# A change to a kernel

A Trainium2 kernel in raw Bass. Each change is traced through the code before it is run; then its result is given, and at the end why.

## The inputs

From the reference program:

~~~python
kernel_name = 'mk_vit_tower_d1_tok_img4096_r4_4be77d'
~~~

The reference program's inputs, by name, type and shape:

~~~text
x: float32 [64, 64, 64, 2]
L0_tok_A_abslog: float32 [64, 64]
L0_tok_A_phase: float32 [64, 64]
L0_attn_Wqkv: float32 [1024, 1088]
L0_attn_Wo: float32 [1024, 1024]
L0_ffn_A_w: float32 [512, 1024]
L0_ffn_B_w: float32 [1024, 512]
L0_ffn_Wq_w: float32 [16, 1024]
L0_ffn_keys: float32 [64, 16]
~~~

## The kernel

This version passes the check below. Parts that the changes do not touch are left out, as marked.

~~~python
import math
from contextlib import ExitStack
import numpy as np
import concourse.bass as bass
from concourse import mybir
F32 = mybir.dt.float32
F16 = mybir.dt.float16
I32 = mybir.dt.int32
ALU = mybir.AluOpType
ACT = mybir.ActivationFunctionType
AX = mybir.AxisListType.X
RMAX = bass.bass_isa.ReduceOp.max
P = 128
BATCH, SEQ, HID = 64, 64, 1024
MODES = 64
HEADS, DH = 32, 32
NE, RANK, TOPK, RDIM = 64, 8, 16, 16
BOT = NE * RANK
KT = HID // P
ZT = BOT // P
WO_PARTS = 4
TILES = BATCH * SEQ // P
EPS = 1e-5
SOFT_SCALE = DH ** -0.5
FFN_SCALE = 32 / TOPK
HALF = 512
NQ, NA, NB = 4, 16, 16
TK = NA + NB + NQ
HC = 4
CHUNKS = SEQ // HC
A_COLS, Q_COLS, B_COLS = slice(0, NA), slice(NA, NA + NQ), slice(NA + NQ, TK)
ROUND = 12582912.0
ROUND_13 = 1536.0
TWO_PI_HI = 6.28125
TWO_PI_LO = 2 * math.pi - TWO_PI_HI
TURN = 6.283185
TAKEN = -3.0e38
FIRST, LAST = -1, TILES + 1
STEADY = (3, TILES - 2)
def has(part, i):
    lo, hi = {"next": (-1, TILES - 2), "attn": (0, TILES - 1), "proj": (1, TILES), "ffn": (2, TILES + 1)}[part]
    return lo <= i <= hi
BANKS = {
    "turn": [("x2_0", "ffn"), ("x2_1", "ffn"), ("qT_0", "attn"), ("qT_1", "attn"),
             ("zT", "ffn"), ("x1_0", "next"), ("x1_1", "next")],
    "wide0": [("q_0", "attn"), ("z", "ffn"), ("f_1", "ffn"), ("o_1", "proj")],
    "wide1": [("q_1", "attn"), ("f_0", "ffn"), ("o_0", "proj")],
    "small": [("kv", "attn"), ("kT", "attn"), ("r", "ffn")],
    "sc0": [("s_0", "attn"), ("p_0", "attn"), ("a_0", "attn")],
    "sc1": [("s_1", "attn"), ("p_1", "attn"), ("a_1", "attn")],
    "sc2": [("s_2", "attn"), ("p_2", "attn")],
    "sc3": [("s_3", "attn"), ("p_3", "attn")],
}
BANK_OF = {user: bank for bank, users in BANKS.items() for user, _ in users}
def uses_before(user, i):
    users = BANKS[BANK_OF[user]]
    at = [u for u, _ in users].index(user)
    if not isinstance(i, int):
        return (i - STEADY[0]) * len(users) + uses_before(user, STEADY[0])
    return (sum(has(part, j) for j in range(FIRST, i) for _, part in users)
            + sum(has(part, i) for _, part in users[:at]))
def wait(eng, sem, value):
    if isinstance(value, int) and value <= 0:
        return
    eng.wait_ge(sem, value)
def steps(eng, body):
    for i in range(FIRST, STEADY[0]):
        body(i, lambda part, i=i: has(part, i))
    with eng.Fori(STEADY[0], STEADY[1]) as i:
        body(i, lambda part: True)
    for i in range(STEADY[1], LAST + 1):
        body(i, lambda part, i=i: has(part, i))
def vit_layer(nc, x, abslog, phase, wqkv, wo, aw, bw, wq, keys,
              ident_c, alibi_c, times_c, out):
    ctx = ExitStack()
    with ctx:
        def sb(name, shape, dt=F32):
            return ctx.enter_context(nc.sbuf_tensor(name, shape, dt))
        def sem(name):
            return ctx.enter_context(nc.semaphore(name))
        h_dram = nc.dram_tensor("h_rows", [BATCH * SEQ, HID], F32, kind="Internal").ap()
        QKV = HID + 2 * DH
        wqkv_s = sb("wqkv_s", [P, 2, KT, QKV], F16)
        wa_s = sb("wa_s", [P, 2, KT, BOT], F16)
        wr_s = sb("wr_s", [P, 2, KT, NE], F16)
        wb_s = sb("wb_s", [P, 2, ZT, HID], F16)
        wo_s = sb("wo_s", [P, 2, KT, HID], F16)
        stage = sb("stage", [P, KT * QKV])
        stage_a = wb_s[:, :, :, :].rearrange("p s k n -> p (s k n)").bitcast(F32)
        ident = sb("ident", [P, P])
        scales = sb("scales", [P, 5, 8])
        consts = sb("consts", [P, 8])
        keys_s = sb("keys_s", [P, RDIM])
        keysT_s = sb("keysT_s", [RDIM, NE])
        wq_s = sb("wq_s", [RDIM, HID])
        RW, QW, AW, OW, BW = range(5)
        ARENA = 17600
        arena = sb("arena", [P, ARENA])
        top = [0]
        def take(cols, dt=F32, rows=P):
            at = top[0]
            n = cols if dt == F32 else (cols + 1) // 2
            top[0] += n
            assert top[0] <= ARENA, top[0]
            v = arena[0:rows, at:at + n]
            return v if dt == F32 else v.bitcast(dt)
        al_s, ph_s = take(MODES, rows=SEQ), take(MODES, rows=SEQ)
        xin = [take(HC * 2 * MODES, rows=BATCH) for _ in range(2)]
# ... lines 109 to 112 left out
        quarter = take(2)
        vtab = [take(SEQ * TK).rearrange("p (h k) -> p h k", k=TK) for _ in range(2)]
        gtab = [take(SEQ * NQ).rearrange("p (h q) -> p h q", q=NQ) for _ in range(2)]
        RW_ = NA * NB
        DW_ = NQ * BATCH
        at_parts = top[0]
        r_full, d_full = ([take(HC * RW_) for _ in range(2)] for _ in range(2))
        r_term, d_term = take(HC * RW_), take(HC * DW_)
        krow = [take(HC * HALF) for _ in range(2)]
        top[0] = at_parts
        turn, turn_abs, etab = (take(SEQ * TK).rearrange("p (h k) -> p h k", k=TK) for _ in range(3))
        top[0] = 0
        h_in = take(HID)
        h_res = take(HID)
        h_mid = take(HID)
        h_out = take(HID)
        xn1, xn2 = h_in, take(HID)
        x1T = take(2 * HID, F16).rearrange("p (s k t) -> p s k t", s=2, k=KT)
        x2T = take(2 * HID, F16).rearrange("p (s k t) -> p s k t", s=2, k=KT)
        attT = take(2 * HID, F16).rearrange("p (s k t) -> p s k t", s=2, k=KT)
        zT = take(2 * BOT, F16).rearrange("p (s k t) -> p s k t", s=2, k=ZT)
        q_then_p = take(HEADS * SEQ)
        q_row = q_then_p[:, 0:HID]
        qT = q_then_p[:, HID:2 * HID].bitcast(F16).rearrange("p (s g t) -> p s g t", s=2, g=KT)
        pT = q_then_p.rearrange("p (u t) -> p u t", t=P)
        k_rep = take(4 * DH)
        k_blk = take(2 * 2 * 4 * SEQ, F16).rearrange("p (s b j k) -> p s b j k", s=2, b=2, j=4)
        v_blk = take(2 * 2 * DH).rearrange("p (b m) -> p b m", b=2)
        probs = take(HEADS * SEQ)
        alibi = take(HEADS * SEQ)
        smax, ssum, srec = take(HEADS), take(HEADS), take(HEADS)
# ... lines 144 to 151 left out
        ps = ctx.enter_context(nc.psum_tensor("ps", [P, 8, HALF], F32))
# ... lines 153 to 155 left out
        passed = sem("passed")
        const_in = sem("const_in")
        tab_in = sem("tab_in")
        x_in = [sem(f"x_in{n}") for n in range(2)]
# ... lines 160 to 164 left out
        exponent_ready = sem("exponent_ready")
# ... lines 166 to 191 left out
        keys_Ts = sem("keys_Ts")
        blocks_zero = sem("blocks_zero")
        alibi_in = sem("alibi_in")
        h_loaded = sem("h_loaded")
        hres_loaded = sem("hres_loaded")
        out_stored = sem("out_stored")
        stats1, stats2 = sem("stats1"), sem("stats2")
        mv_ready = [sem("mean_var1"), sem("mean_var2")]
        rsd = [sem("rstd_steps1"), sem("rstd_steps2")]
        xn1_ready, xn2_ready = sem("xn1_ready"), sem("xn2_ready")
        hi_done = sem("hi_done")
        keys_copied = sem("keys_copied")
        keys_hi = sem("keys_hi")
        max_ready = sem("max_ready")
        shifted = sem("shifted")
        exps_done = sem("exps_done")
        sums = sem("sums")
        probs_ready = sem("probs_ready")
        route = sem("route")
        route_exp = sem("route_exp")
        PREPS = [(AW, g, 0) for g in range(KT)] + [(BW, g, part) for g in range(ZT) for part in range(HID // HALF)]
        def ffn_weight(w):
            if w == AW:
                return stage_a.rearrange("p (m k) -> p m k", m=ZT), wa_s
            return stage[:, 0:ZT * HID].rearrange("p (m k) -> p m k", m=KT), wb_s
        HI = [("x2_0", "ffn"), ("x2_1", "ffn"), ("qT_0", "attn"), ("qT_1", "attn"), ("zT", "ffn"), ("x1_0", "next"), ("x1_1", "next"),
              ("a_0", "attn"), ("a_1", "attn")]
        def hi_after(user, i):
            at = [u for u, _ in HI].index(user)
            if not isinstance(i, int):
                return (i - STEADY[0]) * len(HI) + hi_after(user, STEADY[0])
            return (sum(has(part, j) for j in range(FIRST, i) for _, part in HI)
                    + sum(has(part, i) for _, part in HI[:at + 1]))
        def filled(eng, user, i):
            wait(eng, full[BANK_OF[user]], uses_before(user, i) + 1)
        def emptied(eng, user, i):
            wait(eng, free[BANK_OF[user]], uses_before(user, i) + 1)
        def take_bank(eng, user, i):
            wait(eng, free[BANK_OF[user]], uses_before(user, i))
        def phase1_over(eng):
            eng.wait_ge(krow_ready, SEQ)
            for b in range(2):
                eng.wait_ge(k_stored[b], 64 * CHUNKS // 2)
        def apart(eng):
            eng.sem_inc(passed)
        block = ctx.enter_context(nc.Block())
        @block.sync
        def _(sp):
            for dst, src in ((ident[:, :], ident_c), (al_s, abslog), (ph_s, phase)):
                sp.dma_start(dst, src).then_inc(const_in, 16)
            sp.dma_start(times, times_c).then_inc(tab_in, 16)
            sp.dma_start(keys_s[0:NE, :], keys).then_inc(const_in, 16)
            sp.dma_start(wq_s[:, :], wq).then_inc(const_in, 16)
            x_v = x.rearrange("c h n t -> c (h n t)")
            def load_x(n, buf):
                w = HC * 2 * MODES
                sp.dma_start(xin[buf], x_v[:, bass.ds(n * w, w)]).then_inc(x_in[buf], 16)
            load_x(0, 0)
            load_x(1, 1)
            sp.dma_start(stage[:, :].rearrange("p (k n) -> p k n", k=KT),
                         wqkv.rearrange("(k p) n -> p k n", p=P)).then_inc(wqkv_in, 16)
            sp.dma_start(stage_a.rearrange("p (m k) -> p m k", m=ZT),
                         aw.rearrange("(m p) k -> p m k", p=P)).then_inc(a_in, 16)
            def next_x(n, b):
                wait(sp, xT_ready, n + 1)
                load_x(n + 2, b)
            k_v = h_dram.rearrange("(c h) (qh ql r) -> ql c h qh r", h=SEQ, ql=2, r=RW_)
            def store_k(n, b):
                wait(sp, krow_ready, HC * (n + 1))
                src = krow[b].rearrange("p (h q r) -> p h q r", h=HC, q=2)
                for ql in range(2):
                    for qh in range(2):
                        sp.dma_start(k_v[ql, :, bass.ds(n * HC, HC), qh, :],
                                     src[ql * BATCH:(ql + 1) * BATCH, :, qh, :]).then_inc(k_stored[b], 16)
            next_x(0, 0)
            for n in range(1, 6):
                next_x(n, n % 2)
                store_k(n - 1, (n - 1) % 2)
            with sp.Fori(3, 3 + KT // 2) as j:
                for b in range(2):
                    n = 2 * j + b
                    next_x(n, b)
                    store_k(n - 1, 1 - b)
                    wait(sp, wqkv_lo, n - 5)
                    sp.dma_start(stage[:, bass.ds((n - 6) * HID, HID)],
                                 wo[bass.ds((n - 6) * P, P), :]).then_inc(wo_in, 16)
            for n in range(6 + KT, CHUNKS):
                store_k(n - 1, (n - 1) % 2)
            store_k(CHUNKS - 1, 1)
            phase1_over(sp)
            def load(dst, tile, done):
                sp.dma_start(dst, h_dram[bass.ds(tile * P, P), :]).then_inc(done, 16)
            load(h_in, 0, h_loaded)
            sp.dma_start(alibi, alibi_c).then_inc(alibi_in, 16)
            def step(i, on):
                if isinstance(i, int) and i == 0:
                    sp.wait_ge(wo_lo, WO_PARTS // 2)
                    sp.dma_start(stage[:, 0:ZT * HID].rearrange("p (m k) -> p m k", m=KT),
                                 bw.rearrange("(m p) k -> p m k", p=P)).then_inc(b_in, 16)
                if on("next"):
                    if not isinstance(i, int) or i + 2 < TILES:
                        filled(sp, "x1_1", i)
                        load(h_in, i + 2, h_loaded)
                if on("ffn"):
                    emptied(sp, "f_0", i)
                    apart(sp)
                    emptied(sp, "f_1", i)
                    sp.dma_start(out[bass.ds((i - 2) * P, P), :], h_out).then_inc(out_stored, 16)
                if on("attn"):
                    if on("proj"):
                        emptied(sp, "o_0", i)
                        apart(sp)
                        emptied(sp, "o_1", i)
                    load(h_res, i, hres_loaded)
            steps(sp, step)
            sp.wait_ge(out_stored, 16 * TILES)
        @block.tensor
        def _(pe):
            eye = ident[:, :]
            pe.wait_ge(const_in, 16 * 5)
            for src, at in ((al_s, 0), (ph_s, 1)):
                for half in range(2):
                    mm = pe.matmul(ps[half * 64:half * 64 + 64, at, 0:SEQ], src, ident[0:SEQ, 0:SEQ],
                                   start=True, stop=True)
            mm.then_inc(poles_T, 1)
            pe.matmul(ps[0:RDIM, 2, 0:NE], keys_s[0:NE, :], ident[0:NE, 0:NE],
                      start=True, stop=True).then_inc(keys_T, 1)
            pe.wait_ge(keys_Ts, 1)
# ... lines 320 to 324 left out
            def chunk_turn(n, j, b):
                pe.wait_ge(x_in[b], 16 * (j + 1))
                wait(pe, d_parts_ready, n - 1)
                apart(pe)
                v = xin[b].rearrange("c (h n t) -> c h t n", h=HC, t=2)
                for t in range(2):
                    for h in range(HC):
                        for half in range(2):
                            mm = pe.matmul(ps[half * 64:half * 64 + 64, b, (t * HC + h) * 64:(t * HC + h + 1) * 64],
                                           v[:, h, t, :], ident[0:BATCH, 0:BATCH], start=True, stop=True)
                mm.then_inc(xT_ready, 1)
            def chunk_contract(n, b):
                wait(pe, r_ready, n + 1)
                wait(pe, d_ready, n + 1)
                for h in range(HC):
                    wait(pe, krow_ready, HC * (n - 1) + h + 1)
                    for q in range(2):
                        mm = pe.matmul(ps[:, 4 + h, q * RW_:(q + 1) * RW_],
                                       d_full[b][:, h * DW_ + q * P:h * DW_ + (q + 1) * P],
                                       r_full[b][:, h * RW_:(h + 1) * RW_], start=True, stop=True)
                    mm.then_inc(k_ready, 1)
# ... lines 346 to 358 left out
            def prepare(n):
                w, g, part = PREPS[n]
                src, _ = ffn_weight(w)
                if n in (0, KT):
                    pe.wait_ge(wscale, w + 1)
                if KT <= n < KT + 4:
                    take_bank(pe, f"s_{n % 4}", 1)
                wait(pe, prep_free, n - 3)
                for m in range(4):
                    mm = pe.transpose(bank[f"sc{n % 4}"][:, m * P:(m + 1) * P],
                                      src[:, 4 * part + m, g * P:(g + 1) * P], eye)
                mm.then_inc(prep_full, 1)
# ... lines 371 to 373 left out
            PASSES = ((0, 0), (0, 1), (1, 0))
            def product(dst, xt, w, ktiles, cols):
                return product_part(dst, xt, w, ktiles, cols, 0, ktiles)
            def product_part(dst, xt, w, ktiles, cols, k0, k1):
                for k in range(k0, k1):
                    for n, (s, ws) in enumerate(PASSES):
                        mm = pe.matmul(dst, xt[:, s, k, :], w[:, ws, k, cols],
                                       start=(k == 0 and n == 0), stop=(k == ktiles - 1 and n == 2))
                return mm
            def fill(user, i, mm):
                mm.then_inc(full[BANK_OF[user]], 1)
            def turn(user, i, src, k0, nk):
                take_bank(pe, user, i)
                for k in range(nk):
                    mm = pe.transpose(bank[BANK_OF[user]][:, k * P:(k + 1) * P],
                                      src[:, (k0 + k) * P:(k0 + k + 1) * P], eye)
                fill(user, i, mm)
            def step(i, on):
                if isinstance(i, int) and i == 0:
                    pe.wait_ge(wqkv_lo, KT)
                    pe.wait_ge(router_lo, 1)
                    pe.wait_ge(blocks_zero, 1)
                preparing = isinstance(i, int) and i == 1
                if on("attn"):
                    emptied(pe, "x1_1", i - 1)
                    take_bank(pe, "kv", i)
                    fill("kv", i, product(bank["small"][:, 0:2 * DH], x1T, wqkv_s, KT, slice(HID, QKV)))
                if on("attn"):
                    take_bank(pe, "q_0", i)
                    for k in range(KT):
                        mm = product_part(bank["wide0"], x1T, wqkv_s, KT, slice(0, HALF), k, k + 1)
                        if k == KT - 1:
                            fill("q_0", i, mm)
                        if preparing and k % 2:
                            prepare(KT + k // 2)
                    wait(pe, keys_copied, i + 1)
                    turn("kT", i, k_rep, 0, 1)
                if on("ffn"):
                    wait(pe, xn2_ready, i - 1)
                    turn("x2_0", i, xn2, 0, 4)
                if on("attn"):
                    take_bank(pe, "q_1", i)
                    product_part(bank["wide1"], x1T, wqkv_s, KT, slice(HALF, HID), 0, 4)
                    if preparing:
                        for n in (4, 5):
                            prepare(KT + n)
                if on("ffn"):
                    turn("x2_1", i, xn2, 4, 4)
                if on("attn"):
                    fill("q_1", i, product_part(bank["wide1"], x1T, wqkv_s, KT, slice(HALF, HID), 4, KT))
                if preparing:
                    for n in (6, 7):
                        prepare(KT + n)
                    pe.wait_ge(prep_free, len(PREPS))
                if on("ffn"):
                    emptied(pe, "x2_1", i)
                    take_bank(pe, "r", i)
                    fill("r", i, product(bank["small"][:, 0:NE], x2T, wr_s, KT, slice(0, NE)))
                    take_bank(pe, "z", i)
                    product_part(bank["wide0"], x2T, wa_s, KT, slice(0, BOT), 0, 2)
                if on("attn"):
                    emptied(pe, "q_0", i)
                    turn("qT_0", i, q_row, 0, 4)
                if on("ffn"):
                    product_part(bank["wide0"], x2T, wa_s, KT, slice(0, BOT), 2, 6)
                if on("attn"):
                    emptied(pe, "q_1", i)
                    turn("qT_1", i, q_row, 4, 4)
                if on("ffn"):
                    fill("z", i, product_part(bank["wide0"], x2T, wa_s, KT, slice(0, BOT), 6, KT))
                def scores(n):
                    take_bank(pe, f"s_{n}", i)
                    emptied(pe, f"qT_{n // 2}", i)
                    if n == 0:
                        emptied(pe, "kT", i)
                    for g in range(2):
                        for b in range(2):
# ... lines 451 to 456 left out
                if on("attn"):
                    scores(0)
                    scores(1)
                if on("ffn"):
                    emptied(pe, "z", i)
                    turn("zT", i, zg, 0, ZT)
                if on("attn"):
                    scores(2)
                    scores(3)
                if on("ffn"):
                    emptied(pe, "zT", i)
                    take_bank(pe, "f_0", i)
                    product_part(bank["wide1"], zT, wb_s, ZT, slice(0, HALF), 0, 2)
                if on("next"):
                    wait(pe, xn1_ready, i + 2)
                    turn("x1_0", i, xn1, 0, 4)
                if on("ffn"):
                    fill("f_0", i, product_part(bank["wide1"], zT, wb_s, ZT, slice(0, HALF), 2, ZT))
                    take_bank(pe, "f_1", i)
                    product_part(bank["wide0"], zT, wb_s, ZT, slice(HALF, HID), 0, 2)
                if on("next"):
                    turn("x1_1", i, xn1, 4, 4)
                if on("ffn"):
                    fill("f_1", i, product_part(bank["wide0"], zT, wb_s, ZT, slice(HALF, HID), 2, ZT))
                if on("proj"):
                    if isinstance(i, int) and i == 1:
                        pe.wait_ge(wo_lo, WO_PARTS)
                    emptied(pe, "a_1", i - 1)
                    take_bank(pe, "o_0", i)
                    fill("o_0", i, product(bank["wide1"], attT, wo_s, KT, slice(0, HALF)))
                    take_bank(pe, "o_1", i)
                    fill("o_1", i, product(bank["wide0"], attT, wo_s, KT, slice(HALF, HID)))
                if on("attn"):
# ... lines 490 to 496 left out
                    for u in range(4):
                        emptied(pe, f"p_{u}", i)
                        if u == 0:
                            emptied(pe, "kv", i)
                        att = bank[f"sc{u // 2}"].rearrange("p (c b t) -> p c b t", c=4, b=2)
                        for b in range(2):
# ... lines 503 to 510 left out
        def _(act):
            cp = ACT.Copy
            act.wait_ge(keys_T, 1)
            act.activation(keysT_s[:, :], ps[0:RDIM, 2, 0:NE], cp).then_inc(keys_Ts, 1)
            act.wait_ge(exponent_ready, 1)
            act.activation(etab, etab, ACT.Exp).then_inc(exp_done, 1)
# ... lines 517 to 532 left out
            def chunk(n, j, b):
                if not isinstance(j, int) or j > 0:
                    act.wait_ge(k_stored[b], 64 * j)
                for h in range(HC):
                    wait(act, k_ready, HC * n + h + 1)
                    act.activation(krow[b][:, h * HALF:(h + 1) * HALF], ps[:, 4 + h, :], cp).then_inc(krow_ready, 1)
            for b in range(2):
                chunk(b, 0, b)
# ... lines 541 to 550 left out
            def prepare(n):
                w, g, part = PREPS[n]
                act.wait_ge(prep_full, n + 1)
                act.activation(ffn_weight(w)[1][:, 0, g, part * HALF:(part + 1) * HALF], bank[f"sc{n % 4}"], cp,
                               scale=scales[:, w, 4:5]).then_inc(prep_hi, 1)
            def split_wo(m):
                n = KT // WO_PARTS
                act.activation(wo_s[:, 0, m * n:(m + 1) * n, :],
                               stage[:, m * n * HID:(m + 1) * n * HID].rearrange("p (k n) -> p k n", n=HID), cp,
                               scale=scales[:, OW, 4:5]).then_inc(wo_hi, 1)
            act.wait_ge(wscale, AW + 1)
            for n in range(KT):
                prepare(n)
            phase1_over(act)
            def hi(user, i, dst):
                filled(act, user, i)
                act.activation(dst, bank[BANK_OF[user]], cp).then_inc(hi_done, 1)
            def evac(user, i, dst):
                filled(act, user, i)
                act.activation(dst, bank[BANK_OF[user]], cp).then_inc(free[BANK_OF[user]], 1)
            def halves(t, k0, nk):
                return t[:, 0, k0:k0 + nk, :].rearrange("p k t -> p (k t)")
            def step(i, on):
                preparing = isinstance(i, int) and i == 1
                if on("attn"):
                    filled(act, "kv", i)
                    act.activation(k_rep.rearrange("p (j d) -> p j d", j=4),
                                   bank["small"][:, 0:DH].unsqueeze(1).broadcast_to([P, 4, DH]),
                                   cp).then_inc(keys_copied, 1)
                    for b in range(2):
                        for m in range(2):
                            ins = act.activation(v_blk[m * 64:(m + 1) * 64, b, m * DH:(m + 1) * DH],
                                                 bank["small"][b * 64:(b + 1) * 64, DH:2 * DH], cp)
                    ins.then_inc(free["small"], 1)
                    if preparing:
                        for n in range(4):
                            prepare(KT + n)
                    if isinstance(i, int) and i == 0:
                        act.wait_ge(wscale, OW + 1)
                        split_wo(0)
                    evac("q_0", i, q_row[:, 0:HALF])
                    filled(act, "kT", i)
                    for j in range(4):
                        rows = slice(j * 32, j * 32 + 32)
                        ins = act.activation(k_blk[rows, 0, :, j, :],
                                             bank["small"][rows, 0:P].rearrange("p (b k) -> p b k", b=2), cp)
                    ins.then_inc(keys_hi, 1)
                    if isinstance(i, int) and i == 0:
                        split_wo(1)
                if on("ffn"):
                    hi("x2_0", i, halves(x2T, 0, 4))
                    hi("x2_1", i, halves(x2T, 4, 4))
                if on("attn"):
                    if preparing:
                        for n in range(4, 8):
                            prepare(KT + n)
                    evac("q_1", i, q_row[:, HALF:HID])
                    hi("qT_0", i, halves(qT, 0, 4))
                if on("ffn"):
                    wait(act, route, 8 * (i - 2) + 6)
                    act.activation(r_exp, r_exp, ACT.Exp).then_inc(route_exp, 1)
                if on("attn"):
                    hi("qT_1", i, halves(qT, 4, 4))
                    if isinstance(i, int) and i == 0:
                        split_wo(2)
                if on("ffn"):
                    filled(act, "zT", i)
                    act.activation(halves(zT, 0, ZT), bank["turn"], cp).then_inc(hi_done, 1)
                if on("next"):
                    hi("x1_0", i, halves(x1T, 0, 4))
                    hi("x1_1", i, halves(x1T, 4, 4))
                if on("attn"):
                    for n in range(2):
                        wait(act, shifted, 2 * i + n + 1)
                        v = probs[:, n * 1024:(n + 1) * 1024]
                        act.activation(v, v, ACT.Exp).then_inc(exps_done, 1)
                    if isinstance(i, int) and i == 0:
                        split_wo(3)
                    for u in range(4):
                        evac(f"p_{u}", i, pT[:, 4 * u:4 * u + 4, :].rearrange("p u t -> p (u t)"))
                    for u in range(2):
                        hi(f"a_{u}", i, halves(attT, 4 * u, 4))
            steps(act, step)
        @block.gpsimd
        def _(pool):
            def link(ins, n):
                ins.then_inc(pool_steps, 1)
                pool.wait_ge(pool_steps, n)
# ... lines 639 to 645 left out
            def scale_of_all(w):
                pool.wait_ge(wmax, w + 1)
                pool.partition_all_reduce(scales[:, w, 1:2], scales[:, w, 0:1], P, RMAX).then_inc(wmax_all, 1)
# ... lines 649 to 666 left out
            def chunk(n, b):
                wait(pool, r_parts_ready, n + 1)
                pool.tensor_tensor(r_full[b], r_full[b], r_term, ALU.add).then_inc(r_ready, 1)
                wait(pool, d_parts_ready, n + 1)
                pool.tensor_tensor(d_full[b], d_full[b], d_term, ALU.add).then_inc(d_ready, 1)
# ... lines 672 to 699 left out
            def step(i, on):
                if on("next"):
                    rstd(0, i + 1)
                if isinstance(i, int) and i == -1:
                    scale_of_all(OW)
                if on("proj"):
                    rstd(1, i - 1)
                if isinstance(i, int) and i == 0:
                    scale_of_all(BW)
            steps(pool, step)
        @block.vector
        def _(dve):
            cnt = [0]
            def link(ins):
                cnt[0] += 1
                ins.then_inc(dve_steps, 1)
                dve.wait_ge(dve_steps, cnt[0])
            def wrap(dst, src, n_):
                link(dve.tensor_scalar(n_, src, 1 / (2 * math.pi), ROUND, ALU.mult, ALU.add))
                link(dve.tensor_scalar(n_, n_, ROUND, None, ALU.subtract))
                link(dve.scalar_tensor_tensor(dst, n_, -TWO_PI_HI, src, ALU.mult, ALU.add))
                link(dve.scalar_tensor_tensor(dst, n_, -TWO_PI_LO, dst, ALU.mult, ALU.add))
# ... lines 722 to 746 left out
            link(dve.tensor_scalar(turn_abs, turn, ROUND, ROUND, ALU.add, ALU.subtract))
            dve.tensor_tensor(turn, turn, turn_abs, ALU.subtract).then_inc(turn_ready, 1)
            dve.wait_ge(turn_ready, 1)
            dve.tensor_scalar(turn_abs.bitcast(I32), turn.bitcast(I32), 0x7FFFFFFF, None,
                              ALU.bitwise_and).then_inc(turn_ready, 1)
            def weight_max(w, view):
                dve.tensor_reduce(scales[:, w, 0:1], view, AX, ALU.max, apply_absolute_value=True).then_inc(wmax, 1)
            def weight_scale(w):
                dve.wait_ge(wmax_all, w + 1)
                link(dve.tensor_scalar(scales[:, w, 1:2], scales[:, w, 1:2], 1e-30, None, ALU.max))
                link(dve.tensor_scalar(scales[:, w, 2:3].bitcast(I32), scales[:, w, 1:2].bitcast(I32),
                                       0x7F800000, None, ALU.bitwise_and))
                link(dve.reciprocal(scales[:, w, 3:4], scales[:, w, 2:3]))
                link(dve.tensor_scalar(scales[:, w, 5:6], scales[:, w, 2:3], 0.125, None, ALU.mult))
                dve.tensor_scalar(scales[:, w, 4:5], scales[:, w, 3:4], 8.0, None, ALU.mult).then_inc(wscale, 1)
                dve.wait_ge(wscale, w + 1)
# ... lines 763 to 784 left out
            dve.tensor_tensor(gtab[0], gtab[0], tmp[0], ALU.add).then_inc(tabs_ready, 1)
            dve.tensor_tensor(gtab[1], gtab[1], tmp[1], ALU.subtract).then_inc(tabs_ready, 1)
            dve.wait_ge(tabs_ready, 2)
            dve.wait_ge(router_hi, 1)
            dve.scalar_tensor_tensor(wr_s[:, 1, :, :].rearrange("p k e -> p (k e)"), ps[:, 3, :], scales[:, RW, 4:5],
                                     wr_s[:, 0, :, :].rearrange("p k e -> p (k e)"),
                                     ALU.mult, ALU.subtract).then_inc(router_lo, 1)
            def chunk(n, b):
                hs = bass.ds(n * HC, HC)
                def r_product(dst, v):
                    alpha = vtab[v][:, hs, A_COLS].unsqueeze(3).broadcast_to([P, HC, NA, NB])
                    beta = vtab[v][:, hs, B_COLS].unsqueeze(2).broadcast_to([P, HC, NA, NB])
                    return dve.tensor_tensor(dst.rearrange("p (h a b) -> p h a b", h=HC, a=NA), alpha, beta, ALU.mult)
                def d_product(dst, v):
                    xs = ps[:, b, v * HC * 64:(v + 1) * HC * 64].rearrange("p (h c) -> p h c", h=HC)
                    return dve.tensor_tensor(dst.rearrange("p (h q c) -> p h q c", h=HC, q=NQ),
                                             xs.unsqueeze(2).broadcast_to([P, HC, NQ, BATCH]),
                                             gtab[v][:, hs, :].unsqueeze(3).broadcast_to([P, HC, NQ, BATCH]), ALU.mult)
# ... lines 803 to 818 left out
            with dve.Fori(2, 2 + KT // 2) as j:
                for b in range(2):
# ... lines 821 to 823 left out
                    dve.scalar_tensor_tensor(
                        wqkv_s[:, 1, k, :], stage[:, :].rearrange("p (k n) -> p k n", k=KT)[:, k, :],
                        scales[:, QW, 4:5], wqkv_s[:, 0, k, :], ALU.mult, ALU.subtract).then_inc(wqkv_lo, 1)
            with dve.Fori(2 + KT // 2, CHUNKS // 2) as j:
                for b in range(2):
# ... lines 829 to 837 left out
            def prepare(n):
                w, g, part = PREPS[n]
                cols, dst = slice(part * HALF, (part + 1) * HALF), ffn_weight(w)[1]
                dve.wait_ge(prep_hi, n + 1)
                dve.scalar_tensor_tensor(dst[:, 1, g, cols], bank[f"sc{n % 4}"], scales[:, w, 4:5],
                                         dst[:, 0, g, cols], ALU.mult, ALU.subtract).then_inc(prep_free, 1)
            for n in range(KT):
                prepare(n)
            link(dve.scalar_tensor_tensor(c_score, inv[QW], SOFT_SCALE, inv[QW], ALU.mult, ALU.mult))
            phase1_over(dve)
            def lo(user, i, t, k0, nk):
                wait(dve, hi_done, hi_after(user, i))
                dve.tensor_tensor(t[:, 1, k0:k0 + nk, :].rearrange("p k t -> p (k t)"), bank[BANK_OF[user]],
                                  t[:, 0, k0:k0 + nk, :].rearrange("p k t -> p (k t)"),
                                  ALU.subtract).then_inc(free[BANK_OF[user]], 1)
            def norm_stats(l, src, n):
                for k in range(2):
                    dve.bn_stats(bn[:, l, 6 * k:6 * k + 6], src[:, k * HALF:(k + 1) * HALF]).then_inc(stats1, 1)
                wait(dve, stats1, 2 * (n + 1))
                apart(dve)
                dve.bn_aggr(mv[:, l, :], bn[:, l, :]).then_inc(mv_ready[l], 1)
            def normalise(l, src, dst, n, done):
                wait(dve, rsd[l], 6 * (n + 1))
                dve.tensor_scalar(dst, src, mv[:, l, 0:1], rs[:, l, 5:6], ALU.subtract, ALU.mult).then_inc(done, 1)
            def split_wo(m):
                n = KT // WO_PARTS
                cols = slice(m * n * HID, (m + 1) * n * HID)
                dve.wait_ge(wo_hi, m + 1)
                dve.scalar_tensor_tensor(wo_s[:, 1, m * n:(m + 1) * n, :].rearrange("p k n -> p (k n)"),
                                         stage[:, cols], scales[:, OW, 4:5],
                                         wo_s[:, 0, m * n:(m + 1) * n, :].rearrange("p k n -> p (k n)"),
                                         ALU.mult, ALU.subtract).then_inc(wo_lo, 1)
            def step(i, on):
                if on("next"):
                    wait(dve, h_loaded, 16 * (i + 2))
                    norm_stats(0, h_in, i + 1)
                if on("attn"):
                    wait(dve, keys_hi, i + 1)
                    for j in range(4):
                        rows = slice(j * 32, j * 32 + 32)
                        ins = dve.tensor_tensor(k_blk[rows, 1, :, j, :],
                                                bank["small"][rows, 0:P].rearrange("p (b k) -> p b k", b=2),
                                                k_blk[rows, 0, :, j, :], ALU.subtract)
                    ins.then_inc(free["small"], 1)
                if on("ffn"):
                    lo("x2_0", i, x2T, 0, 4)
                    lo("x2_1", i, x2T, 4, 4)
                if on("next"):
                    normalise(0, h_in, xn1, i + 1, xn1_ready)
                if isinstance(i, int) and i == 0:
                    split_wo(0)
                if isinstance(i, int) and i == 1:
                    for n in range(KT, len(PREPS)):
                        prepare(n)
                if on("ffn"):
                    t = i - 2
                    filled(dve, "r", i)
                    base = 8 * t
                    dve.tensor_scalar(r_sc, bank["small"][:, 0:NE], inv[RW], None, ALU.mult).then_inc(free["small"], 1)
                    emptied(dve, "r", i)
                    apart(dve)
                    dve.max(m8a, r_sc).then_inc(route, 1)
                    wait(dve, route, base + 1)
                    apart(dve)
                    dve.match_replace(r_w1, m8a, r_sc, TAKEN).then_inc(route, 1)
                    wait(dve, route, base + 2)
                    apart(dve)
                    dve.max(m8b, r_w1).then_inc(route, 1)
                    wait(dve, route, base + 3)
                    apart(dve)
                    dve.match_replace(r_w2, m8b, r_w1, TAKEN).then_inc(route, 1)
                    wait(dve, route, base + 4)
                    dve.tensor_scalar(r_sel, r_w2, TAKEN, None, ALU.is_equal).then_inc(route, 1)
                    dve.tensor_scalar(r_exp, r_sc, m8a[:, 0:1], None, ALU.subtract).then_inc(route, 1)
                    wait(dve, route_exp, t + 1)
                    dve.scalar_tensor_tensor(r_gate, r_exp, 1.0, r_sel, ALU.mult, ALU.mult,
# ... lines 914 to 928 left out
                def biased(n):
                    filled(dve, f"s_{n}", i)
                    cols = slice(n * HALF, (n + 1) * HALF)
                    dve.scalar_tensor_tensor(probs[:, cols], bank[f"sc{n}"], c_score, alibi[:, cols],
                                             ALU.mult, ALU.add).then_inc(free[f"sc{n}"], 1)
                p3 = probs.rearrange("p (h k) -> p h k", h=HEADS)
                def row_max(n):
                    emptied(dve, f"s_{2 * n + 1}", i)
                    hh = slice(n * 16, (n + 1) * 16)
                    dve.tensor_reduce(smax[:, hh], p3[:, hh, :], AX, ALU.max).then_inc(max_ready, 1)
                if on("attn"):
                    if isinstance(i, int) and i == 0:
                        dve.wait_ge(alibi_in, 16)
                    biased(0)
                    biased(1)
                if on("ffn"):
                    lo("zT", i, zT, 0, ZT)
                if on("attn"):
                    row_max(0)
                    biased(2)
                    biased(3)
                if on("attn"):
                    row_max(1)
                if on("next"):
                    lo("x1_0", i, x1T, 0, 4)
                def result(n, user):
                    filled(dve, user, i)
                    cols = slice(n * HALF, (n + 1) * HALF)
                    dve.scalar_tensor_tensor(h_out[:, cols], bank[BANK_OF[user]], c_ffn, h_mid[:, cols],
                                             ALU.mult, ALU.add).then_inc(free[BANK_OF[user]], 1)
                if on("ffn"):
                    wait(dve, out_stored, 16 * (i - 2))
                    result(0, "f_0")
                if on("attn"):
                    for n in range(2):
                        wait(dve, max_ready, 2 * i + n + 1)
                        hh = slice(n * 16, (n + 1) * 16)
                        dve.tensor_tensor(p3[:, hh, :], p3[:, hh, :],
                                          smax[:, hh].unsqueeze(2).broadcast_to([P, 16, SEQ]),
                                          ALU.subtract).then_inc(shifted, 1)
                if on("next"):
                    lo("x1_1", i, x1T, 4, 4)
                if on("ffn"):
                    result(1, "f_1")
                if on("attn"):
                    for n in range(2):
                        hh = slice(n * 16, (n + 1) * 16)
                        wait(dve, exps_done, 2 * i + n + 1)
                        dve.tensor_reduce(ssum[:, hh], p3[:, hh, :], AX, ALU.add).then_inc(sums, 1)
                        wait(dve, sums, 4 * i + 2 * n + 1)
                        dve.reciprocal(srec[:, hh], ssum[:, hh]).then_inc(sums, 1)
                        wait(dve, sums, 4 * i + 2 * n + 2)
                        for u in (2 * n, 2 * n + 1):
                            hh = slice(u * 8, (u + 1) * 8)
                            dve.tensor_tensor(p3[:, hh, :], p3[:, hh, :],
                                              srec[:, hh].unsqueeze(2).broadcast_to([P, 8, SEQ]),
                                              ALU.mult).then_inc(probs_ready, 1)
                if isinstance(i, int) and i == 0:
                    dve.wait_ge(b_in, 16)
                    weight_max(BW, stage[:, 0:ZT * HID])
                    weight_scale(BW)
                    link(dve.scalar_tensor_tensor(c_ffn, inv[AW], FFN_SCALE, inv[BW], ALU.mult, ALU.mult))
                if on("proj"):
                    wait(dve, hres_loaded, 16 * i)
                    for n, user in ((0, "o_0"), (1, "o_1")):
                        filled(dve, user, i)
                        cols = slice(n * HALF, (n + 1) * HALF)
                        dve.scalar_tensor_tensor(h_mid[:, cols], bank[BANK_OF[user]], c_proj, h_res[:, cols],
# ... lines 997 to 1018 left out
def _slopes(n):
    base = 2.0 ** (-2.0 ** (-(math.log2(n) - 3)))
    return (base ** np.arange(1, n + 1, dtype=np.float64)).astype(np.float32)
def _constants():
    ident = np.eye(P, dtype=np.float32)
    pos = np.arange(SEQ)
    bias = _slopes(HEADS)[None, :, None] * (pos[None, None, :] - pos[:, None, None]).astype(np.float32)
    bias = np.where(pos[None, None, :] <= pos[:, None, None], bias, np.float32(-1e30)).astype(np.float32)
    alibi = np.concatenate([bias, bias]).reshape(P, HEADS * SEQ)
    powers = np.zeros((2, TK), np.float32)
    for cols, unit in ((A_COLS, NB), (Q_COLS, NA * NB), (B_COLS, 1)):
        powers[1, cols] = np.arange(cols.stop - cols.start)
        powers[0, cols] = unit * powers[1, cols]
    times = np.ascontiguousarray(np.broadcast_to(powers.reshape(-1), (P, 2 * TK)))
    return {"ident": ident, "alibi": alibi, "times": times}
_INS = ["x", "L0_tok_A_abslog", "L0_tok_A_phase", "L0_attn_Wqkv", "L0_attn_Wo",
        "L0_ffn_A_w", "L0_ffn_B_w", "L0_ffn_Wq_w", "L0_ffn_keys"]
def kernel(**inputs):
# ... lines 1037 to 1040 left out
    for name, a in [(n, inputs[n]) for n in _INS] + list(_constants().items()):
        a = np.ascontiguousarray(a)
        arrays[f"in_{name}"] = a
        args.append(nc.dram_tensor(f"in_{name}", a.shape, mybir.dt.from_np(a.dtype), kind="ExternalInput").ap())
    out = nc.dram_tensor("out_rows", [BATCH * SEQ, HID], F32, kind="ExternalOutput").ap()
# ... lines 1046 to 1049 left out
~~~

## The check

Each version is built for the chip and then run in the instruction-level simulator with its race detector on. The run must end, and the outputs must be finite and agree with the reference within bounds. A version can fail by a data race, a semaphore race, a deadlock, NaN or inf, wrong values, a read of memory that it has not written, or a refusal by the build. The simulator fills memory that was never written with NaN and refuses most reads of bytes that still belong to an earlier tile.

## Change 1, to the kernel above

~~~diff
--- before.py
+++ after.py
@@ -41,8 +41,7 @@
     lo, hi = {"next": (-1, TILES - 2), "attn": (0, TILES - 1), "proj": (1, TILES), "ffn": (2, TILES + 1)}[part]
     return lo <= i <= hi
 BANKS = {
-    "turn": [("x2_0", "ffn"), ("x2_1", "ffn"), ("qT_0", "attn"), ("qT_1", "attn"),
-             ("zT", "ffn"), ("x1_0", "next"), ("x1_1", "next")],
+    "turn": [("qT_0", "attn"), ("qT_1", "attn"), ("zT", "ffn")],
     "wide0": [("q_0", "attn"), ("z", "ffn"), ("f_1", "ffn"), ("o_1", "proj")],
     "wide1": [("q_1", "attn"), ("f_0", "ffn"), ("o_0", "proj")],
     "small": [("kv", "attn"), ("kT", "attn"), ("r", "ffn")],
@@ -92,9 +91,8 @@
         consts = sb("consts", [P, 8])
         keys_s = sb("keys_s", [P, RDIM])
         keysT_s = sb("keysT_s", [RDIM, NE])
-        wq_s = sb("wq_s", [RDIM, HID])
         RW, QW, AW, OW, BW = range(5)
-        ARENA = 17600
+        ARENA = 18624
         arena = sb("arena", [P, ARENA])
         top = [0]
         def take(cols, dt=F32, rows=P):
@@ -119,6 +117,7 @@
         r_full, d_full = ([take(HC * RW_) for _ in range(2)] for _ in range(2))
         r_term, d_term = take(HC * RW_), take(HC * DW_)
         krow = [take(HC * HALF) for _ in range(2)]
+        wq_s = krow[0][0:RDIM, 0:HID]
         top[0] = at_parts
         turn, turn_abs, etab = (take(SEQ * TK).rearrange("p (h k) -> p h k", k=TK) for _ in range(3))
         top[0] = 0
@@ -131,6 +130,7 @@
         x2T = take(2 * HID, F16).rearrange("p (s k t) -> p s k t", s=2, k=KT)
         attT = take(2 * HID, F16).rearrange("p (s k t) -> p s k t", s=2, k=KT)
         zT = take(2 * BOT, F16).rearrange("p (s k t) -> p s k t", s=2, k=ZT)
+        x_rows = take(2 * HID, F16)
         q_then_p = take(HEADS * SEQ)
         q_row = q_then_p[:, 0:HID]
         qT = q_then_p[:, HID:2 * HID].bitcast(F16).rearrange("p (s g t) -> p s g t", s=2, g=KT)
@@ -199,6 +199,8 @@
         mv_ready = [sem("mean_var1"), sem("mean_var2")]
         rsd = [sem("rstd_steps1"), sem("rstd_steps2")]
         xn1_ready, xn2_ready = sem("xn1_ready"), sem("xn2_ready")
+        x1_hi, x1_lo, x1_turned = sem("x1_hi"), sem("x1_lo"), sem("x1_turned")
+        x2_hi, x2_lo, x2_turned = sem("x2_hi"), sem("x2_lo"), sem("x2_turned")
         hi_done = sem("hi_done")
         keys_copied = sem("keys_copied")
         keys_hi = sem("keys_hi")
@@ -214,8 +216,7 @@
             if w == AW:
                 return stage_a.rearrange("p (m k) -> p m k", m=ZT), wa_s
             return stage[:, 0:ZT * HID].rearrange("p (m k) -> p m k", m=KT), wb_s
-        HI = [("x2_0", "ffn"), ("x2_1", "ffn"), ("qT_0", "attn"), ("qT_1", "attn"), ("zT", "ffn"), ("x1_0", "next"), ("x1_1", "next"),
-              ("a_0", "attn"), ("a_1", "attn")]
+        HI = [("qT_0", "attn"), ("qT_1", "attn"), ("zT", "ffn"), ("a_0", "attn"), ("a_1", "attn")]
         def hi_after(user, i):
             at = [u for u, _ in HI].index(user)
             if not isinstance(i, int):
@@ -241,7 +242,7 @@
                 sp.dma_start(dst, src).then_inc(const_in, 16)
             sp.dma_start(times, times_c).then_inc(tab_in, 16)
             sp.dma_start(keys_s[0:NE, :], keys).then_inc(const_in, 16)
-            sp.dma_start(wq_s[:, :], wq).then_inc(const_in, 16)
+            sp.dma_start(wq_s, wq).then_inc(const_in, 16)
             x_v = x.rearrange("c h n t -> c (h n t)")
             def load_x(n, buf):
                 w = HC * 2 * MODES
@@ -288,9 +289,17 @@
                     sp.wait_ge(wo_lo, WO_PARTS // 2)
                     sp.dma_start(stage[:, 0:ZT * HID].rearrange("p (m k) -> p m k", m=KT),
                                  bw.rearrange("(m p) k -> p m k", p=P)).then_inc(b_in, 16)
+                if on("ffn"):
+                    wait(sp, x2_lo, i - 1)
+                    if not isinstance(i, int) or i > 2:
+                        filled(sp, "z", i - 1)
+                    sp.dma_start_transpose(x2T.rearrange("p s k t -> p (s k) t"), x_rows).then_inc(x2_turned, 16)
                 if on("next"):
+                    wait(sp, x1_lo, i + 2)
+                    if on("attn"):
+                        filled(sp, "q_1", i)
+                    sp.dma_start_transpose(x1T.rearrange("p s k t -> p (s k) t"), x_rows).then_inc(x1_turned, 16)
                     if not isinstance(i, int) or i + 2 < TILES:
-                        filled(sp, "x1_1", i)
                         load(h_in, i + 2, h_loaded)
                 if on("ffn"):
                     emptied(sp, "f_0", i)
@@ -395,7 +404,7 @@
                     pe.wait_ge(blocks_zero, 1)
                 preparing = isinstance(i, int) and i == 1
                 if on("attn"):
-                    emptied(pe, "x1_1", i - 1)
+                    wait(pe, x1_turned, 16 * (i + 1))
                     take_bank(pe, "kv", i)
                     fill("kv", i, product(bank["small"][:, 0:2 * DH], x1T, wqkv_s, KT, slice(HID, QKV)))
                 if on("attn"):
@@ -408,17 +417,12 @@
                             prepare(KT + k // 2)
                     wait(pe, keys_copied, i + 1)
                     turn("kT", i, k_rep, 0, 1)
-                if on("ffn"):
-                    wait(pe, xn2_ready, i - 1)
-                    turn("x2_0", i, xn2, 0, 4)
                 if on("attn"):
                     take_bank(pe, "q_1", i)
                     product_part(bank["wide1"], x1T, wqkv_s, KT, slice(HALF, HID), 0, 4)
                     if preparing:
                         for n in (4, 5):
                             prepare(KT + n)
-                if on("ffn"):
-                    turn("x2_1", i, xn2, 4, 4)
                 if on("attn"):
                     fill("q_1", i, product_part(bank["wide1"], x1T, wqkv_s, KT, slice(HALF, HID), 4, KT))
                 if preparing:
@@ -426,7 +430,7 @@
                         prepare(KT + n)
                     pe.wait_ge(prep_free, len(PREPS))
                 if on("ffn"):
-                    emptied(pe, "x2_1", i)
+                    wait(pe, x2_turned, 16 * (i - 1))
                     take_bank(pe, "r", i)
                     fill("r", i, product(bank["small"][:, 0:NE], x2T, wr_s, KT, slice(0, NE)))
                     take_bank(pe, "z", i)
@@ -467,15 +471,10 @@
                     emptied(pe, "zT", i)
                     take_bank(pe, "f_0", i)
                     product_part(bank["wide1"], zT, wb_s, ZT, slice(0, HALF), 0, 2)
-                if on("next"):
-                    wait(pe, xn1_ready, i + 2)
-                    turn("x1_0", i, xn1, 0, 4)
                 if on("ffn"):
                     fill("f_0", i, product_part(bank["wide1"], zT, wb_s, ZT, slice(0, HALF), 2, ZT))
                     take_bank(pe, "f_1", i)
                     product_part(bank["wide0"], zT, wb_s, ZT, slice(HALF, HID), 0, 2)
-                if on("next"):
-                    turn("x1_1", i, xn1, 4, 4)
                 if on("ffn"):
                     fill("f_1", i, product_part(bank["wide0"], zT, wb_s, ZT, slice(HALF, HID), 2, ZT))
                 if on("proj"):
@@ -572,6 +571,10 @@
                 return t[:, 0, k0:k0 + nk, :].rearrange("p k t -> p (k t)")
             def step(i, on):
                 preparing = isinstance(i, int) and i == 1
+                if on("ffn"):
+                    wait(act, xn2_ready, i - 1)
+                    wait(act, x1_turned, 16 * (i + 1))
+                    act.activation(x_rows[:, 0:HID], xn2, cp).then_inc(x2_hi, 1)
                 if on("attn"):
                     filled(act, "kv", i)
                     act.activation(k_rep.rearrange("p (j d) -> p j d", j=4),
@@ -597,9 +600,6 @@
                     ins.then_inc(keys_hi, 1)
                     if isinstance(i, int) and i == 0:
                         split_wo(1)
-                if on("ffn"):
-                    hi("x2_0", i, halves(x2T, 0, 4))
-                    hi("x2_1", i, halves(x2T, 4, 4))
                 if on("attn"):
                     if preparing:
                         for n in range(4, 8):
@@ -613,12 +613,16 @@
                     hi("qT_1", i, halves(qT, 4, 4))
                     if isinstance(i, int) and i == 0:
                         split_wo(2)
+                if on("next"):
+                    wait(act, xn1_ready, i + 2)
+                    if on("ffn"):
+                        wait(act, x2_turned, 16 * (i - 1))
+                    elif on("attn"):
+                        wait(act, x1_turned, 16 * (i + 1))
+                    act.activation(x_rows[:, 0:HID], xn1, cp).then_inc(x1_hi, 1)
                 if on("ffn"):
                     filled(act, "zT", i)
                     act.activation(halves(zT, 0, ZT), bank["turn"], cp).then_inc(hi_done, 1)
-                if on("next"):
-                    hi("x1_0", i, halves(x1T, 0, 4))
-                    hi("x1_1", i, halves(x1T, 4, 4))
                 if on("attn"):
                     for n in range(2):
                         wait(act, shifted, 2 * i + n + 1)
@@ -880,8 +884,8 @@
                                                 k_blk[rows, 0, :, j, :], ALU.subtract)
                     ins.then_inc(free["small"], 1)
                 if on("ffn"):
-                    lo("x2_0", i, x2T, 0, 4)
-                    lo("x2_1", i, x2T, 4, 4)
+                    wait(dve, x2_hi, i - 1)
+                    dve.tensor_tensor(x_rows[:, HID:2 * HID], xn2, x_rows[:, 0:HID], ALU.subtract).then_inc(x2_lo, 1)
                 if on("next"):
                     normalise(0, h_in, xn1, i + 1, xn1_ready)
                 if isinstance(i, int) and i == 0:
@@ -950,7 +954,8 @@
                 if on("attn"):
                     row_max(1)
                 if on("next"):
-                    lo("x1_0", i, x1T, 0, 4)
+                    wait(dve, x1_hi, i + 2)
+                    dve.tensor_tensor(x_rows[:, HID:2 * HID], xn1, x_rows[:, 0:HID], ALU.subtract).then_inc(x1_lo, 1)
                 def result(n, user):
                     filled(dve, user, i)
                     cols = slice(n * HALF, (n + 1) * HALF)
@@ -966,8 +971,6 @@
                         dve.tensor_tensor(p3[:, hh, :], p3[:, hh, :],
                                           smax[:, hh].unsqueeze(2).broadcast_to([P, 16, SEQ]),
                                           ALU.subtract).then_inc(shifted, 1)
-                if on("next"):
-                    lo("x1_1", i, x1T, 4, 4)
                 if on("ffn"):
                     result(1, "f_1")
                 if on("attn"):
~~~

### Trace

1. The diff in order.
 - `BANKS["turn"]` drops x2_0, x2_1, x1_0 and x1_1, leaving three users.
 - `wq_s` loses its own tensor, and `ARENA` goes from 17600 to 18624.
 - `wq_s` becomes `krow[0][0:RDIM, 0:HID]`.
 - `x_rows`, [128, 2048] F16, is new in the arena.
 - Six semaphores are new: x1/x2 times hi/lo/turned.
 - `HI` drops to five entries.
 - The DMA to `wq_s` takes the view.
 - SP gains two transposes per step, into x2T and x1T, and drops `filled(sp, "x1_1", i)`.
 - PE drops four `turn` calls and waits on x1_turned and x2_turned.
 - ACT gains two copies into the low half of `x_rows` and drops four `hi` calls.
 - DVE gains two subtractions into the high half and drops four `lo` calls.

2. Space. The arena grows by 1024 fp32 columns, 4096 bytes per partition. The old `wq_s` of [16, 1024] fp32 also reserved 4096 bytes per partition. The growth is zero. `x_rows` takes 2048/2 = 1024 columns, so the arena constant matches the shift of the later tiles.

3. Bank counts. `uses_before` and `hi_after` are computed from the two lists. Both lists keep qT_0, qT_1, zT in the order in which PE fills them (qT_0, qT_1, then zT). ACT increments hi_done in the order qT_0, qT_1, zT, a_0, a_1, which equals `HI`. No printed line names a removed user any more, so no lookup fails there. The lists close cleanly.

4. Does the new `wq_s` share bytes with something live? From `at_parts`, r_full and d_full take 4 × 1024 = 4096 columns, and r_term and d_term take 2048 more, so krow[0] begins at offset 6144. `wq_s` covers 6144 to 7168 on partitions 0-15. The overlay `turn, turn_abs, etab` takes 3 × 64 × 36 = 6912 columns, with etab at 4608 to 6912. So 768 columns of `wq_s` lie inside etab. The DMA write is covered, because PE waits `const_in, 16 * 5` before poles_T. The read for the router weights belongs after `pe.wait_ge(keys_Ts, 1)`. ACT issues `act.activation(etab, etab, ACT.Exp)` after exponent_ready, and no printed wait orders that after PE's read. The PE read (lines 320 to 324) and the DVE write of etab (within 722 to 746) are left out. A race or clobbered weights is a strong suspicion, but the deciding lines are not printed.

5. Reuse of krow[0] by chunk copies. ACT writes it after `wait(act, k_ready, HC * n + h + 1)`, and PE raises k_ready in chunk_contract, later in PE's program. The Trainium skill's TensorE page says matmuls complete in program order, so the router read is over by then, provided it sits in those early lines. That side closes.

6. Transpose legality. The data are fp16, the source has 128 partitions, the destination is SBUF, and the issuer is SP. The Trainium skill's DMA page requires HWDGE, a 2-byte dtype, a partition count that is a multiple of 16, and 32-byte alignment. All tile offsets printed in the main layout are multiples of 512 columns up to x_rows, so alignment holds. Both transposes come from SP, which is one stream by that page's definition. Block (s k) of the result holds column s·1024 + k·128 + p of `x_rows`, matching `xt[:, s, k, :]`.

7. First trips of x1. At i = -1, ACT waits xn1_ready ≥ 1, copies, and x1_hi = 1. DVE waits 1, and x1_lo = 1. SP waits `i + 2` = 1 and transposes, giving x1_turned = 16. At i = 0, PE waits 16·1. ACT at i = 0 and 1 takes the `elif` and waits 16·(i + 1) before overwriting `x_rows`. SP waits for `filled(sp, "q_1", i)` before replacing x1T; q_1 is the last matmul of step i to read x1T. The h_in load follows x1_lo, which follows both readers of xn1. No hole appears.

8. First trips of x2. At i = 2, ACT waits xn2_ready ≥ 1 and x1_turned ≥ 48; transposes at i = -1, 0, 1 supply 48. x2_hi = 1, x2_lo = 1, SP transposes, and x2_turned = 16; PE waits 16. ACT's next x1 copy waits x2_turned ≥ 16. From i = 3, SP also waits for z of step i - 1, which reads x2T after r. At a middle step i = 10, the requirement is 176, and steps -1 to 9 supply 11 × 16 = 176. The steady loop balances.

9. Last trips. TILES = 64 × 64 / 128 = 32. `has("next", i)` holds for i = -1 to 30, so the x1 transpose is issued 32 times and x1_turned ends at 512. `has("ffn", i)` holds for i = 2 to 33. ACT's new lines under `on("ffn")` contain `wait(act, x1_turned, 16 * (i + 1))`, without a guard on "next" or a cap:
 - i = 31: needs 512, supplied by the transpose at i = 30.
 - i = 32: needs 528.
 - i = 33: needs 544.

10. Can anything supply the missing 16 at i = 32? The only printed increment of x1_turned is the transpose under `on("next")` in SP, false for i = 31, 32 and 33. The helper `wait` skips only integer values ≤ 0, and 528 is passed on. `steps` runs i = 30 to 33 as unrolled trips, so the wait is emitted. ACT stops at i = 32 before x2_hi reaches 31. DVE's `wait(dve, x2_hi, i - 1)` needs 31, SP's `wait(sp, x2_lo, i - 1)` needs 31, and PE's x2_turned needs 496. All of them stop, and SP never reaches `out_stored` = 512. This hang depends on no timing.

11. Remaining places. At i = 31, "next" is off, the x2 transpose needs x2_lo = 30, and that is supplied. DVE's x2 subtraction reads the xn2 that it later rewrites on its own queue, after x2_hi has shown ACT's read finished; part of that later code is left out. DVE's operands there are SBUF on full partitions, so both inputs start in one quadrant.

12. Weighing. The hang at i = 32 follows from printed lines alone on every schedule: 528 asked, 512 available. The overlap of `wq_s` with etab would be met earlier in time and could be reported as a race, but its two deciding accesses sit in unprinted lines. The forecast is a deadlock in the drain steps, with the early race as the main alternative.

Verdict before the run: it deadlocks (chance of passing: 2 in 100).

### Result

The version failed with a data race.

~~~text
RaceCondition: Single-core race (core 0)
READ(arena) without proper synchronization with prior op WRITE(arena) which is Pool instruction #8, but this READ is only synchronized with Pool instructions through #4.
Prior Instruction I-3215 :  PL TensorTensor wait:S[tab_in]>=16 out=[dt.float32@arena_set+11786:[[18624, 128], [1, 2304]]] in=[dt.float32@arena_set+1152:[[18624, 128], [1, 64], [0, 36]], dt.float32@arena_set+1984:[[18624, 128], [0, 64], [1, 36]]] op=AluOpType.mult  update:S[exponent_ready]++1
Current Instruction I-379 :  PE Matmult wait:S[keys_Ts]>=1 out=[dt.float32@ps_set+1536:[[4096, 128], [1, 64]]] in=[dt.float32@keysT_s_set:[[64, 16], [1, 64]], dt.float32@arena_set+13322:[[18624, 16], [1, 128]]] start_tensor_calc=True stop_tensor_calc=True tile_size=(32, 128) tile_position=(0, 0) 
~~~

## Trying a fix

Step 4's overlap: Pool instruction #8 writes `etab`, columns 11786 to 14090; PE's read of `wq_s` begins at 13322, synchronized through #4 only. `krow[0]`'s second half, from 14346, clears the overlay. Step 10's unreachable 528 is mended too: from i = 32, `x_rows` was last read by the x2 transpose.

~~~diff
--- before.py
+++ after.py
@@ -118,5 +118,5 @@
         r_term, d_term = take(HC * RW_), take(HC * DW_)
         krow = [take(HC * HALF) for _ in range(2)]
-        wq_s = krow[0][0:RDIM, 0:HID]
+        wq_s = krow[0][0:RDIM, HID:2 * HID]
         top[0] = at_parts
         turn, turn_abs, etab = (take(SEQ * TK).rearrange("p (h k) -> p h k", k=TK) for _ in range(3))
@@ -574,5 +574,8 @@
                 if on("ffn"):
                     wait(act, xn2_ready, i - 1)
-                    wait(act, x1_turned, 16 * (i + 1))
+                    if not isinstance(i, int) or i < TILES:
+                        wait(act, x1_turned, 16 * (i + 1))
+                    else:
+                        wait(act, x2_turned, 16 * (i - 2))
                     act.activation(x_rows[:, 0:HID], xn2, cp).then_inc(x2_hi, 1)
                 if on("attn"):
~~~

`wq_s` now spans 14346 to 15370, past `etab` and inside `krow[0]`, so no space is added. The drain waits ask 480 and 496 of `x2_turned`, exactly what 30 and 31 earlier transposes supply; i = 31 still asks 512 of `x1_turned`. The remaining risks are a left-out scratch view in that half of `krow[0]` and the transposes, which the early race kept from being tried. A pass is more likely than not. Chance of passing: 77 in 100.

The patched version passed the check.

The run confirms the patched version in the simulator; it was not run on a chip. The patch cures the race by giving `wq_s` columns that the overlay does not cover, and the whole change is kept. The drain hunk was not tested alone. Its `x2_turned` wait repeats an order that ACT already has through `route`, which follows PE's wait on `x2_turned`, so no overlap is given up.

## Why change 1 failed

The rule comes from the code and the message: two accesses to shared bytes, at least one of them a write, need an order between them, and for two engines that order takes a wait chain. Before the change, `wq_s` was its own tensor, and that alone kept PE's read and the table write apart.

The Trainium skill's architecture page says that engines are independent and that unsynchronised access to the same memory is a real hazard. A chip could read table values as router weights; which order it would take was not run.

The trace in hindsight. Step 4 found the overlap and the missing order, but step 12 ranked a hang at i = 32 above a fault in the prologue. The printed lines made the race likely without settling it, since the PE read and the code that raises `exponent_ready` are left out.

Step 4 also assumed a DVE writer of `etab`; the message names Pool. Its sentence "The DMA write is covered" holds for PE and ACT through `const_in` and `keys_T`. For the Pool write it rests on left-out lines, and the message reports no race with the DMA.

The hang of steps 9 and 10 stands on the code, but the failing run stopped at the race and did not show it. The patched version removes it by asking for `x1_turned` only while i < TILES, and for `x2_turned` after that.

To carry over. When a tensor moves into an arena that is laid out twice, compute its column range against every overlay and require an order, such as a wait chain, between each pair of accesses by different engines or DMAs that share bytes, where at least one of the two writes; such an unordered pair in the prologue ranks before a hang in the last trips.
